# A change to a kernel

A Trainium2 kernel in Tile. Each change is traced through the code before it is run; then its result is given, and at the end why.

## The inputs

From the reference program:

~~~python
kernel_name = 'mk_conv_seq_d4_conv_nchw512_0ebaa5'
~~~

The reference program's inputs, by name, type and shape:

~~~text
x: float32 [8, 512, 32, 32]
L0_conv_gn_scale: float32 [512]
L0_conv_gn_bias: float32 [512]
L0_conv_qkv_w: float32 [1536, 512]
L0_conv_qkv_b: float32 [1536]
L0_conv_proj_w: float32 [512, 512]
L0_conv_proj_b: float32 [512]
L0_conv_inl_w: float32 [512, 512]
L0_conv_inl_b: float32 [512]
L1_conv_Wq: float32 [64, 512]
L1_conv_bq: float32 [64]
L1_conv_Wk: float32 [64, 512]
L1_conv_bk: float32 [64]
L1_conv_Wv: float32 [512, 512]
L1_conv_bv: float32 [512]
L2_conv_bias: float32 [512]
L2_conv_up_filter: float32 [12]
L2_conv_down_filter: float32 [12]
L3_conv_router_w: float32 [8, 512]
L3_conv_router_b: float32 [8]
L3_conv_w1: float32 [8, 128, 512, 1, 1]
L3_conv_w2: float32 [8, 128, 128, 3, 3]
L3_conv_w3: float32 [8, 512, 128, 1, 1]
L3_conv_g1: float32 [128]
L3_conv_b1: float32 [128]
L3_conv_m1: float32 [128]
L3_conv_v1: float32 [128]
L3_conv_g2: float32 [128]
L3_conv_b2: float32 [128]
L3_conv_m2: float32 [128]
L3_conv_v2: float32 [128]
L3_conv_g3: float32 [512]
L3_conv_b3: float32 [512]
L3_conv_m3: float32 [512]
L3_conv_v3: float32 [512]
~~~

## The kernel

This version passes the check below. Parts that the changes do not touch are left out, as marked.

~~~python
from contextlib import ExitStack, nullcontext
import concourse.bass as bass
import concourse.tile as tile
from concourse import mybir
from concourse.bass import ts
from concourse.masks import make_identity
from concourse._compat import with_exitstack
F32 = mybir.dt.float32
BF16 = mybir.dt.bfloat16
AF = mybir.ActivationFunctionType
ALU = mybir.AluOpType
AX = mybir.AxisListType
PSUM = bass.MemoryType.PSUM
DRAM = bass.MemoryType.DRAM
P = 128
B, C, H, W = 8, 512, 32, 32
S = H * W
CC = C // P
SC = S // P
HALF = 512
NH = 8
HD = C // NH
NE = 8
NTAP = 12
SQRT2 = 2.0 ** 0.5
UR, UC = 8, 16
IR, IC = 9, 14
OR, OC = 9, 14
EDGE = 3
NT = 8
QR = C // 2
WX = 2 * C + 9 * P
WU = 2 * C + 12 * P
PARTS = ("A11", "A12", "-A22", "S1", "S2", "S3", "S4")
BOUND = 1e20
def tile_conv_sequence(tc: tile.TileContext, a: dict, out: bass.AP):
    redo = tile_sequence(tc, a, out, False)
    with tc.If(redo > 0):
        tile_sequence(tc, a, out, True)
@with_exitstack
def tile_sequence(ctx: ExitStack, tc: tile.TileContext, a: dict, out: bass.AP, shifted: bool):
    nc = tc.nc
    run = "s" if shifted else "u"
    const = ctx.enter_context(tc.tile_pool(name=f"const_{run}", bufs=1))
    big = ctx.enter_context(tc.tile_pool(name=f"big_{run}", bufs=7))
    work = ctx.enter_context(tc.tile_pool(name=f"work_{run}", bufs=2))
    small = ctx.enter_context(tc.tile_pool(name=f"small_{run}", bufs=4))
    spill = ctx.enter_context(tc.tile_pool(name=f"spill_{run}", bufs=1, space=DRAM))
    ps_sc = ctx.enter_context(tc.tile_pool(name=f"ps_sc_{run}", bufs=2, space=PSUM))
    ps_tp = ctx.enter_context(tc.tile_pool(name=f"ps_tp_{run}", bufs=2, space=PSUM))
    ps_mm = ctx.enter_context(tc.tile_pool(name=f"ps_mm_{run}", bufs=2, space=PSUM))
    def big_tile(name, shape):
        return big.tile(shape, F32, tag="big", name=name)
    def bank(pool=None, name="mm"):
        pool = pool or ps_mm
        return pool.tile([P, HALF], F32, tag="bank", name=name)
    def tmp(name, n=HALF):
        if n == HALF:
            return work.tile([P, n], F32, tag="half", name=name, bufs=2)
        return work.tile([P, n], F32, tag="tmp", name=name, bufs=6)
    def sums(name):
        return work.tile([P, S], F32, tag="sums", name=name, bufs=2)
    def load_x(b):
        t = big_tile(f"x_{b}", [P, CC, S])
        for cc in range(CC):
            nc.sync.dma_start(t[:, cc, :], a["x"][b, ts(cc, P), :])
        return t
    x_next = load_x(0)
    ident = const.tile([P, P], F32, name="ident")
    make_identity(nc, ident)
    group_mean = const.tile([P, P], F32, name="group_mean")
# ... lines 72 to 74 left out
    eps = const.tile([P, 1], F32, name="eps")
    nc.vector.memset(eps, 1e-5)
    def load_const(key, pool=const):
        t = pool.tile(list(a[key].shape), F32, name=key, bufs=1)
        nc.gpsimd.dma_start(t, a[key])
        return t
    gn_scale, gn_bias = load_const("gn_scale"), load_const("gn_bias")
    qkv_b, inl_b, proj_b = load_const("qkv_b"), load_const("inl_b"), load_const("proj_b")
    ones = const.tile([P, P], F32, name="ones")
    nc.vector.memset(ones, 1.0)
    seen = const.tile([P, HALF], F32, name="seen")
    nc.vector.memset(seen, 0.0)
    NG = 2 * CC
    seen_sums = const.tile([P, B, 2 * NG], F32, name="seen_sums")
    nc.vector.memset(seen_sums, 0.0)
    v_row = const.tile([P, C], F32, name="v_row")
    qk1_b = const.tile([P, 1], F32, name="qk1_b")
    nc.gpsimd.dma_start(qk1_b[0:HD, :], a["bq"])
    nc.gpsimd.dma_start(qk1_b[HD:P, :], a["bk"])
    row_bias = const.tile([P, C], F32, name="row_bias")
    bias2 = tmp("bias2")
    up_op = const.tile([P, UR * UC], F32, name="up_op")
    up_left_op = const.tile([P, UR * UC], F32, name="up_left_op")
    dn_op = const.tile([P, OR * OC], F32, name="dn_op")
    up63_op = const.tile([P, P], F32, name="up63_op")
    nc.vector.memset(up63_op, 0.0)
    dn63_op = const.tile([P, 3 * W], F32, name="dn63_op")
    def layer2_constants():
        both = big_tile("setup", [P, 2, S])
        setup, apart = both[:, 0, :], both[:, 1, :]
        used = [0]
        def scratch(name, n):
            used[0] += n
            assert used[0] <= S, used
            return setup[:, used[0] - n : used[0]]
        counts = {
            "part": ([1, 1], 0, 1), "tap": ([1, NTAP], 0, 0),
            "first_in": ([IR, (P - 1) // IR], IR, 0), "first_up": ([UC, (P - 1) // UC], UC, 0),
            "first_in63": ([3, (P - 1) // 3], 3, 0),
# ... lines 114 to 118 left out
        for name, (pattern, base, per_partition) in counts.items():
            t = counts[name] = scratch(name, pattern[1])
            nc.gpsimd.iota(
                t, [pattern], base=base, channel_multiplier=per_partition,
                allow_small_or_imprecise_dtypes=True,
            )
        taps_up, taps_dn = scratch("taps_up", NTAP), scratch("taps_dn", NTAP)
# ... lines 126 to 128 left out
        def wide(t, n):
            return t.unsqueeze(1).to_broadcast([P, n, NTAP])
        def placed(name, idx, taps):
            n = idx.shape[1]
            t = scratch(f"placed_{name}", n)
            at = apart[:, 0 : n * NTAP].rearrange("p (n k) -> p n k", k=NTAP)
            nc.vector.tensor_tensor(
                at, idx.unsqueeze(2).to_broadcast([P, n, NTAP]), wide(tap, n), ALU.is_equal
            )
            nc.vector.tensor_tensor(at, at, wide(taps, n), ALU.mult)
            nc.vector.tensor_reduce(t, at, AX.X, ALU.add)
            return t
        tap, part = counts["tap"], counts["part"]
        def rows_of(name, width):
            row = scratch(f"row_{name}", 1)
            first = counts[f"first_{name}"]
            nc.vector.tensor_scalar(first, first, part, None, ALU.is_le)
            nc.vector.tensor_reduce(row, first, AX.X, ALU.add)
            col = scratch(f"col_{name}", 1)
            nc.vector.scalar_tensor_tensor(col, row, float(-width), part, ALU.mult, ALU.add)
            return row, col
        def tap_index(name, mul, by):
            t = counts[name]
            add = scratch(f"add_{name}", 1)
            nc.vector.tensor_scalar_mul(add, by, float(mul))
            nc.vector.tensor_scalar_add(t, t, add)
            return t
        def outer(op, rows, cols):
            nr, ncol = rows.shape[1], cols.shape[1]
            nc.vector.tensor_tensor(
                op.rearrange("p (r c) -> p r c", c=ncol),
                rows.unsqueeze(2).to_broadcast([P, nr, ncol]),
                cols.unsqueeze(1).to_broadcast([P, nr, ncol]),
                ALU.mult,
            )
        yield
# ... lines 165 to 172 left out
        indices |= {
            "ur63": tap_index("ur63", -2, in_r), "uc63": tap_index("uc63", -2, in_c),
            "dr63": counts["dr63"], "dc63": tap_index("dc63", -1, part),
        }
        yield
# ... lines 178 to 185 left out
                yield
            cols = placed(col, indices[col], taps)
            outer(op, rows[row], cols)
            yield
    ypad = [
        spill.tile([(H + 5) * W, C], F32, name=f"ypad_{run}_{i}", tag=f"ypad_{i}") for i in range(2)
    ]
    rim0 = tmp("rim0")
    nc.gpsimd.memset(rim0, 0.0)
    def late_loads():
        nc.sync.dma_start(v_row, a["v_b"].partition_broadcast(P))
        nc.sync.dma_start(row_bias, a["bv"].partition_broadcast(P))
        nc.sync.dma_start(bias2, a["bias"].partition_broadcast(P))
        for t in ypad:
            nc.sync.dma_start(t[0 : 3 * W], rim0[0 : 3 * W])
            nc.sync.dma_start(t[(H + 3) * W :], rim0[0 : 2 * W])
    pooled = const.tile([P, CC, B], F32, name="pooled")
    router_w = const.tile([P, CC, NE], F32, name="router_w")
    router_b = const.tile([P, NE], F32, name="router_b")
    rw = const.tile([P, B, NE], F32, name="rw")
    mixed = [spill.tile([P, WX], F32, name=f"mixed_{run}_{b}", tag=f"mixed_{b}") for b in range(B)]
    def pooled_mean(b):
        mean = small.tile([P, CC], F32, tag="mean", bufs=1, name=f"mean_{b}")
        nc.vector.tensor_scalar_mul(mean, pooled[:, :, b], 1.0 / S)
        return mean
    def route(b, mean):
        ps = bank(ps_tp, f"router_{b}")
        for cc in range(CC):
            nc.tensor.matmul(
                ps[:, 0:NE], mean[:, cc : cc + 1].to_broadcast([P, P]), router_w[:, cc, :],
                start=(cc == 0), stop=(cc == CC - 1),
            )
        nc.vector.tensor_add(rw[:, b, :], ps[:, 0:NE], router_b)
        nc.scalar.activation(rw[:, b, :], rw[:, b, :], AF.Sigmoid)
    def premix(b, halves=False):
        half, slots = NE // 2, 2 if halves else 3
        read = big_tile(f"experts_{b}", [P, 2, NE, QR])
        pieces = [(at, min(QR, WX - at)) for at in range(0, WX, QR)]
        views, made = {}, {}
        def load(i):
            at, n = pieces[i]
            slot = i % slots
            if slot < 2:
                views[i] = [read[:, slot, ts(h, half), 0:n] for h in range(2)]
                nc.sync.dma_start(read[:, slot, :, 0:n], a["experts"][:, :, at : at + n])
                return
            views[i] = [
                sums(f"experts_{b}_{i}_{h}").rearrange("p (e n) -> p e n", e=half)[:, :, 0:n]
                for h in range(2)
            ]
            for h in range(2):
                nc.sync.dma_start(views[i][h], a["experts"][:, ts(h, half), at : at + n])
        for i in range(slots):
            load(i)
        yield
        for i, (at, n) in enumerate(pieces):
            lo, hi = views.pop(i)
            def scaled(e):
                for h, t in enumerate((lo, hi)):
                    which = e + half * h
                    nc.scalar.activation(
                        t[:, e, :], t[:, e, :], AF.Copy, scale=rw[:, b, which : which + 1]
                    )
            def added(dst, x, y):
                nc.gpsimd.tensor_add(dst, x, y)
            if i % 2 == 0:
                acc = tmp(f"mix_{b}_{i}", S if halves else HALF)
            dst = acc[:, (i % 2) * QR : (i % 2) * QR + n]
            scaled(0)
            scaled(1)
            if halves:
                yield
            added(lo[:, 0:2, :], lo[:, 0:2, :], hi[:, 0:2, :])
            scaled(2)
            added(lo[:, 2, :], lo[:, 2, :], hi[:, 2, :])
            added(lo[:, 0, :], lo[:, 0, :], lo[:, 2, :])
            scaled(3)
            added(lo[:, 3, :], lo[:, 3, :], hi[:, 3, :])
            added(lo[:, 1, :], lo[:, 1, :], lo[:, 3, :])
            added(dst, lo[:, 0, :], lo[:, 1, :])
            if i % 2 == 1 or i == len(pieces) - 1:
                first = at + n - (i % 2 * QR + n)
                nc.gpsimd.dma_start(mixed[b][:, first : at + n], acc[:, 0 : at + n - first])
            if i + slots < len(pieces):
                load(i + slots)
            yield
    spilled = [spill.tile([C, S], F32, name=f"spill_{run}_{b}", tag=f"spill_{b}") for b in range(B)]
    def row_shifts(name, q, k, dst):
        neg_max = small.tile([P, SC], F32, tag="neg_max", name=f"neg_max_{name}")
        for ic in range(SC):
            ps = ps_sc.tile([P, S], F32, tag="scores", name=f"rows_{name}_{ic}")
            for h in range(2):
                nc.tensor.matmul(
                    ps[:, ts(h, HALF)], q[h][:, ts(ic, P)], k[h], start=True, stop=True
                )
            nc.vector.tensor_reduce(neg_max[:, ic : ic + 1], ps, AX.X, ALU.max, negate=True)
        ps = ps_sc.tile([P, S], F32, tag="scores", name=f"shift_{name}")
        for ic in range(SC):
            nc.tensor.transpose(ps[0:1, ts(ic, P)], neg_max[:, ic : ic + 1], ident)
        for d in dst:
            nc.vector.tensor_copy(d, ps[0:1, :])
    def scores_T(ps, k, q, shift):
        for r in range(2):
            nc.tensor.matmul(ps[r], k[r], q[r], start=True, stop=(shift is None))
        if shift is not None:
            for r in range(2):
                nc.tensor.matmul(
                    ps[r], ones[HD * r : HD * r + 1, :], shift[r], start=False, stop=True
                )
    def channel_stats(b, x):
        stats = sums(f"stats_{b}")[:, 0 : CC * 2 * 6].rearrange(
            "p (c h s) -> p c h s", c=CC, h=2
        )
        mv = small.tile([P, CC, 2], F32, tag="mv", bufs=2, name=f"mv_{b}")
        for cc in range(CC):
            for h in range(2):
                nc.vector.bn_stats(stats[:, cc, h, :], x[:, cc, ts(h, HALF)])
            nc.vector.bn_aggr(mv[:, cc, :], stats[:, cc, :, :].rearrange("p h s -> p (h s)"))
        return mv
    def norm_factors(b, mv):
        mean_c, var_c = mv[:, :, 0], mv[:, :, 1]
        ps = bank(ps_tp, f"gn_mean_{b}")
        nc.tensor.matmul(ps[:, 0:CC], group_mean, mean_c, start=True, stop=True)
        mean = small.tile([P, CC], F32, tag="gmean", bufs=2, name=f"gmean_{b}")
        nc.vector.tensor_copy(mean, ps[:, 0:CC])
        dev = small.tile([P, CC], F32, tag="gdev", bufs=2, name=f"gdev_{b}")
        nc.vector.tensor_sub(dev, mean_c, mean)
        nc.vector.tensor_mul(dev, dev, dev)
        nc.vector.tensor_add(dev, dev, var_c)
        ps = bank(ps_tp, f"gn_var_{b}")
        nc.tensor.matmul(ps[:, 0:CC], group_mean, dev, start=True, stop=True)
        mul = small.tile([P, CC], F32, tag="gmul", bufs=2, name=f"gmul_{b}")
        nc.scalar.activation(mul, ps[:, 0:CC], AF.Sqrt, bias=eps)
        nc.vector.reciprocal(mul, mul)
        nc.vector.tensor_mul(mul, mul, gn_scale)
        add = small.tile([P, CC], F32, tag="gadd", bufs=2, name=f"gadd_{b}")
        nc.vector.tensor_mul(add, mean, mul)
        nc.vector.tensor_sub(add, gn_bias, add)
        return mul, add
    def group_norm(b, x, mul, add):
        h = big_tile(f"h_{b}", [P, CC, S])
        for cc in range(CC):
            nc.vector.tensor_scalar(
                h[:, cc, :], x[:, cc, :], mul[:, cc : cc + 1], add[:, cc : cc + 1],
                ALU.mult, ALU.add,
            )
        return h
    def project(ps, w, col, src, sh):
        for cc in range(CC):
            nc.tensor.matmul(
                ps, w[:, cc, col : col + P], src[:, cc, ts(sh, HALF)],
                start=(cc == 0), stop=(cc == CC - 1),
            )
    stored = {
        key: spill.tile([P, len(PARTS), 2, QR], F32, name=f"stored_{run}_{key}", tag=f"w_{key}")
        for key in ("q", "k", "v", "inl", "proj", "v1")
    }
    def weight(key, b):
        if not b:
            return weight_sums(key, *weight_quarters(key, tmp(f"raw_{key}", S)))
        t = wpool.tile([P, len(PARTS), 2, QR], F32, tag="w", name=f"w_{key}_{b}", bufs=3)
        nc.sync.dma_start(t, stored[key])
        return t
    def weight_quarters(key, raw):
        t = wpool.tile([P, len(PARTS), 2, QR], F32, tag="w", name=f"w_{key}_0", bufs=3)
        src = a["qkv_wT"][:, "qkv".index(key) * C :] if key in "qkv" else a[key + "_wT"]
        raw = raw.rearrange("p (a cc o) -> p a cc o", a=2, o=QR)
        a21, a22 = raw[:, 0], raw[:, 1]
        for dst, i, j in ((t[:, 0], 0, 0), (t[:, 1], 0, 1), (a21, 1, 0), (a22, 1, 1)):
            nc.sync.dma_start(
                dst, src[j * QR : j * QR + QR, i * QR : i * QR + QR].rearrange(
                    "(cc p) o -> p cc o", p=P
                )
            )
        return t, a21, a22
    def weight_sums(key, t, a21, a22, held=None):
        if held is not None:
            for i in (3, 5, 2):
                nc.gpsimd.tensor_copy(t[:, i, 0, 0:1], held)
        nc.gpsimd.tensor_add(t[:, 3], a21, a22)
        nc.gpsimd.tensor_sub(t[:, 4], t[:, 3], t[:, 0])
        nc.gpsimd.tensor_sub(t[:, 5], t[:, 0], a21)
        nc.gpsimd.tensor_sub(t[:, 6], t[:, 1], t[:, 4])
        nc.gpsimd.tensor_scalar(t[:, 2], a22, -1.0, None, ALU.mult)
        nc.gpsimd.dma_start(stored[key], t)
        return t
    def first_sums(t, a21, a22, held):
        nc.vector.tensor_copy(t[:, 3, 0, 0:1], held)
        nc.vector.tensor_add(t[:, 3], a21, a22)
        nc.vector.tensor_sub(t[:, 4], t[:, 3], t[:, 0])
    def first_rest(t, a21, a22):
        nc.vector.tensor_copy(t[:, 5, 0, 0:1], t[:, 4, 0, 0:1])
        nc.vector.tensor_sub(t[:, 5], t[:, 0], a21)
        nc.scalar.mul(t[:, 2], a22, -1.0)
        nc.vector.tensor_sub(t[:, 6], t[:, 1], t[:, 4])
        nc.gpsimd.dma_start(stored["q"], t)
        return t
    def sum_tiles(name):
        made = big_tile(f"T_{name}", [P, 8, HALF])
        at = ((0, 1), (7, 2), (6, 3), (5, 4))
        return [[made[:, i, :] for i in pair] for pair in at]
    def quarter_sum(t, src, cc, which):
        b11, b12 = src[:, cc, 0:HALF], src[:, cc, HALF:S]
        b21, b22 = src[:, cc + 2, 0:HALF], src[:, cc + 2, HALF:S]
        operands = ((b12, b11), (b22, t[0][cc]), (b22, b12), (t[1][cc], b21))
        for i in which:
            nc.vector.tensor_sub(t[i][cc], *operands[i])
    def quarter_sums(name, src):
        t = sum_tiles(name)
        for cc in range(2):
            quarter_sum(t, src, cc, range(4))
        return t
    def product(name, wt, src, sums_of, made, rows=False, within=None):
        banks = {"A": [bank(name=f"{name}_A{u}") for u in range(2)]}
        for key in "XY":
            two = ps_sc.tile([P, S], F32, tag="scores", name=f"{name}_{key}")
# ... lines 402 to 408 left out
        for what, key, part, data in order:
# ... lines 410 to 434 left out
    def all_of(gen):
        for _ in gen:
            pass
    def pair_tmp(name):
        t = tmp(name, S)
        return [t[:, ts(u, HALF)] for u in range(2)]
    def channels(name, dst, bias):
        keep = {}
        def made(what, u, ps):
# ... lines 444 to 461 left out
    def positions(name, dst, row=None):
        keep = {}
        def made(what, u, ps):
            def at(half, cols):
                return dst[:, 4 * half + 2 * u : 4 * half + 2 * u + 2, ts(cols, QR)]
            def two(t):
                return t.rearrange("p (s o) -> p s o", o=QR)
            def wide(cols):
                return row[:, ts(cols, QR)].unsqueeze(1).to_broadcast([P, 2, QR])
            ps = two(ps)
            if what in ("P1", "U2", "U3") and u == 0:
                keep[what] = pair_tmp(f"{name}_{what}")
                if what == "P1" and row is not None:
                    keep["P1+"] = pair_tmp(f"{name}_{what}_hi")
            first = two(keep["P1"][u])
            second = first if row is None else two(keep["P1+"][u])
            if what == "P1":
                if row is None:
                    nc.scalar.copy(first, ps)
                else:
                    nc.vector.tensor_add(first, ps, wide(0))
                    nc.vector.tensor_add(second, ps, wide(1))
            elif what == "C11":
                if row is None:
                    nc.scalar.copy(at(0, 0), ps)
                else:
                    nc.vector.tensor_add(at(0, 0), ps, wide(0))
            elif what in ("U2", "U3"):
                nc.vector.tensor_add(two(keep[what][u]), ps, first if what == "U2" else second)
            else:
                to, term = {
                    "C22": (at(1, 1), two(keep["U3"][u])),
# ... lines 494 to 498 left out
    def inner_step(name, hf):
        keep = {}
        def step(t, c, half):
            dst = hf[:, c, ts(half, HALF)]
            nc.vector.scalar_tensor_tensor(dst, t, 0.1, dst, ALU.mult, ALU.add)
        def tanh(t, ps, c):
            nc.scalar.activation(t, ps, AF.Tanh, bias=inl_b[:, c : c + 1])
        def made(what, u, ps):
            if what in ("P1", "C11", "U2", "U3") and u == 0:
                keep[what] = pair_tmp(f"{name}_{what}")
            if what == "P1":
                nc.scalar.copy(keep["P1"][u], ps)
            elif what == "C11":
                tanh(keep["C11"][u], ps, u)
                step(keep["C11"][u], u, 0)
            elif what in ("U2", "U3"):
                nc.vector.tensor_add(keep[what][u], ps, keep["P1"][u])
            else:
                term, c = {"C22": ("U3", u + 2), "C21": ("P1", u + 2), "C12": ("U2", u)}[what]
                t = keep[term][u]
                nc.vector.tensor_add(t, ps, t)
                tanh(t, t, c)
                if what == "C21":
                    step(t, c, 0)
                elif what == "C12":
                    step(t, c, 1)
                    step(keep["U3"][u], u + 2, 1)
        return made
    def residual(name, x):
        keep = {}
        def made(what, u, ps):
# ... lines 530 to 541 left out
            if add is None:
                nc.vector.tensor_add(dst, ps, dst)
            else:
                nc.vector.scalar_tensor_tensor(dst, ps, add, dst, ALU.add, ALU.add)
            t = keep["P1"][u]
            if what == "U2":
                nc.vector.tensor_add(x12, x12, t)
            elif what == "U3":
                lower = x[:, u + 2, :].rearrange("p (h n) -> p h n", h=2)
                nc.vector.tensor_add(
                    lower, lower, t.unsqueeze(1).to_broadcast([P, 2, HALF])
                )
        return made
    def layer0(b, x, norm, w):
        h = group_norm(b, x, *norm)
        if b == 0:
            first_sums(*held["q"], h[:, CC - 1, 0:1])
        t = quarter_sums(f"h_{b}", h)
        if b == 0:
            w["q"] = first_rest(*held["q"])
            for key in "kv":
                w[key] = weight_sums(key, *held[key], t[3][1][:, 0:1])
        fixed = tc.manual_schedule(engines={mybir.EngineType.Activation, mybir.EngineType.SP}) if b else nullcontext()
        with fixed:
            q = big_tile(f"q_{b}", [P, CC, S])
            parts = product(f"q_{b}", w["q"], h, t, channels(f"q_{b}", q, qkv_b[:, 0:CC]))
            for _ in range(2):
                next(parts)
            mixing = iter(())
            if b:
                mixing = premix(b - 1)
                next(mixing)
                route(b - 1, pooled_mean(b - 1))
            for _ in range(2):
                next(mixing, None)
            all_of(parts)
            if b == 0:
                nc.vector.tensor_add(row_bias, row_bias, bias2)
            w["inl"] = weight("inl", b)
            k = big_tile(f"k_{b}", [P, CC, S])
            parts = product(
                f"k_{b}", w["k"], h, t, channels(f"k_{b}", k, qkv_b[:, CC : 2 * CC])
            )
            for _ in range(2):
                next(parts)
            early = small.tile([P, 1], F32, tag="early", bufs=1, name=f"early_{b}")
            tc.keep_in_program_order(nc.scalar.activation(early, eps, AF.Exp))
            for _ in range(3):
                next(mixing, None)
            all_of(parts)
            w["proj"] = weight("proj", b)
            for _ in range(2):
                next(mixing, None)
            v = big_tile(f"v_{b}", [P, SC, C])
            parts = product(f"v_{b}", w["v"], h, t, positions(f"v_{b}", v, v_row), rows=True)
            next(parts)
            all_of(mixing)
            all_of(parts)
            w["v1"] = weight("v1", b)
        hf = big_tile(f"hf_{b}", [P, CC, S])
        rows = [slice(HD * r, HD * r + HD) for r in range(2)]
        shifts = None
        if shifted:
            shifts = big_tile(f"shifts_{b}", [P, CC, S])
            for oc in range(CC):
# ... lines 607 to 614 left out
        def scores(t):
            g, jc = divmod(t, SC)
            oc, sh = groups[g]
            apart = t == 1
            if apart:
                ps = [bank(ps_tp, f"scores_{b}_{t}_{r}") for r in range(2)]
            else:
                pair = ps_sc.tile([P, S], F32, tag="scores", name=f"scores_{b}_{t}")
                ps = [pair[:, ts(r, HALF)] for r in range(2)]
            for r in range(2):
                for c in range(2):
                    nc.tensor.matmul(
                        ps[r][rows[c]],
                        k[rows[r], oc, jc * P + c * HD : jc * P + c * HD + HD],
                        q[rows[r], oc, ts(sh, HALF)],
                        start=True, stop=(shifts is None),
                    )
            if shifts is not None:
                for r in range(2):
                    for c in range(2):
                        nc.tensor.matmul(
                            ps[r][rows[c]], ones[HD * r : HD * r + 1, 0:HD],
                            shifts[HD * r : HD * r + 1, oc, ts(sh, HALF)],
                            start=False, stop=True,
                        )
            e = tmp(f"e_{b}_{t}", S)
            if apart:
                for r in range(2):
                    nc.scalar.activation(e[:, ts(r, HALF)], ps[r], AF.Exp, scale=HD ** -0.5)
            else:
                nc.scalar.activation(e, pair, AF.Exp, scale=HD ** -0.5)
            exps[t] = e
            if jc == 1:
                accs[g] = sums(f"acc_{b}_{g}")
                nc.vector.tensor_add(accs[g], exps[t - 1], e)
            elif 1 < jc < SC - 1:
                nc.vector.tensor_add(accs[g], accs[g], e)
            elif jc == SC - 1:
                nc.vector.scalar_tensor_tensor(
                    accs[g], accs[g], 1.0, e, ALU.mult, ALU.add,
                    accum_out=seen_sums[:, b, g : g + 1],
                )
        def weighted(t):
# ... lines 658 to 663 left out
            for r in range(2):
                for c in range(2):
                    nc.tensor.matmul(
                        avs[g][r][rows[c]], v[rows[r], jc, ts(2 * oc + c, HD)],
                        e[rows[r], ts(c, HALF)],
                        start=(jc == 0), stop=(jc == SC - 1),
                    )
            if jc == SC - 1:
                part = tmp(f"part_{b}_{g}", HALF)
                nc.scalar.copy(part, avs[g][0])
                nc.vector.tensor_add(hf[:, oc, ts(sh, HALF)], avs[g][1], part)
        def totalled(g):
            acc, ps = accs.pop(g), avs.pop(g)[0]
            for r in range(2):
                nc.tensor.matmul(
                    ps[rows[r]], ones[:, 0:HD], acc[:, ts(r, HALF)], start=True, stop=True
                )
            totals[g] = ps
            copies[g] = tmp(f"inv_{b}_{g}", HALF)
        def inverse(g, part):
            at = ts(part, QR)
            nc.vector.reciprocal(copies[g][:, at], totals[g][:, at])
        def scaled(g):
            oc, sh = groups[g]
            dst = hf[:, oc, ts(sh, HALF)]
            nc.vector.tensor_mul(dst, dst, copies[g])
        def copied(g):
            inv = copies.pop(g)
            nc.scalar.activation(
                inv, inv, AF.Copy, accum_out=seen_sums[:, b, NG + g : NG + g + 1]
            )
        def closing(g, at):
            if at == 0:
                totalled(g)
                inverse(g, 0)
            elif at == 1:
                inverse(g, 1)
            elif at == 2:
                scaled(g)
            elif at == 5:
                copied(g)
# ... lines 705 to 718 left out
            def last_total():
                quarter_sum(t_hf, hf, 0, (0, 1))
                for at in range(3):
                    closing(last_g, at)
                quarter_sum(t_hf, hf, 1, (0, 1))
                quarter_sum(t_hf, hf, 0, (2, 3))
                quarter_sum(t_hf, hf, 1, (2, 3))
# ... lines 726 to 748 left out
    def layer1(b, x, w, midway):
# ... lines 750 to 781 left out
        inv = small.tile([P, SC], F32, tag="inv1", bufs=2, name=f"inv1_{b}")
# ... lines 783 to 831 left out
        halo = Halo(b)
        def write(eng, ic, cols):
            eng.dma_start(ypad[b % 2][3 * W + P * ic : 3 * W + P * ic + P, cols], y[:, ic, cols])
        def written(what, u):
# ... lines 836 to 854 left out
    def weighted_rows(b, eT, v, inv, y, written):
# ... lines 856 to 863 left out
        def by_two(op, dst, one, two):
            for h in range(2):
                j = slice(2 * h, 2 * h + 2)
                op(dst[:, j], one[:, j], two[:, j])
        add, sub = nc.vector.tensor_add, nc.vector.tensor_sub
        banks = {"A": [bank(name=f"av1_{b}_A{u}") for u in range(2)]}
        for key in "XY":
            two = ps_sc.tile([P, S], F32, tag="scores", name=f"av1_{b}_{key}")
            banks[key] = [two[:, ts(u, HALF)] for u in range(2)]
        keep = {what: pair_tmp(f"av1_{b}_{what}") for what in ("P1", "U2", "W")}
        def scaled(src, ic, col):
            for i in range(2):
                dst = y[:, ic + i, ts(col, QR)]
                nc.vector.scalar_tensor_tensor(
                    dst, src[:, ts(i, QR)], inv[:, ic + i : ic + i + 1], dst, ALU.mult, ALU.add
                )
# ... lines 880 to 919 left out
    class Halo:
        def __init__(self, b):
            self.b, self.src, self.pairs = b, ypad[b % 2], {}
            self.last = work.tile([3 * W, C], F32, tag="halo63", name=f"halo63_{b}", bufs=1)
        def tile(self, t):
            if t // 2 not in self.pairs:
                self.pairs[t // 2] = big_tile(f"halo_{self.b}_{t // 2}", [P, 8, C])
            return self.pairs[t // 2][:, 4 * (t % 2) : 4 * (t % 2) + 4, :]
        def read(self, dst, row, col, nr, ncol):
            at = self.src[row * W + col]
            pixels = bass.AP(at.tensor, at.offset, [[C, ncol], [W * C, nr], [1, C]])
            nc.sync.dma_start(dst[0 : ncol * nr], pixels)
        def columns(self, c):
            if c == 0:
                return 0, IC - EDGE, up_left_op
            return 8 * c - 3, IC - EDGE * (c == 3), up_op
        def load(self, t):
            for c in range(4):
                at, n, _ = self.columns(c)
                self.read(self.tile(t)[:, c, :], 4 * t, at, IR, n)
        def load_last(self):
            self.read(self.last, H, 0, 3, W)
    def layer2(b, halo, freed=lambda t: None):
        up = []
        def leak(dst, ps, name):
            t = tmp(f"leak_{name}")[0 : dst.shape[0], :]
            nc.scalar.mul(t, ps, 0.2 * SQRT2)
            nc.vector.scalar_tensor_tensor(dst, ps, SQRT2, t, ALU.mult, ALU.max)
        def upsample(t):
# ... lines 949 to 951 left out
            for c in (0, 2):
# ... lines 953 to 955 left out
                else:
                    pair = ps_sc.tile([P, S], F32, tag="scores", name=f"up_{b}_{t}_{c}")
                    ps = [pair[:, ts(i, HALF)] for i in range(2)]
                for i in range(2):
                    _, n, op = halo.columns(c + i)
                    nc.tensor.matmul(
                        ps[i], op[0 : IR * n, :], halo.tile(t)[0 : IR * n, c + i, :],
# ... lines 963 to 967 left out
        def down_block(rows, cc, first, last, t, c, opens, closes):
            r0, r1 = max(4 * t - 3, 0), min(4 * t + 5, H - 1)
            c0, c1 = max(8 * c - 3, 0), min(8 * c + 10, W - 1)
            k = P - UC if t == 0 else P
            op = dn_op[0:k].rearrange("p (r c) -> p r c", c=OC)
            for s, part in enumerate(halves):
                nc.tensor.matmul(
                    rows[part, r0 - first : r1 + 1 - first, c0 : c1 + 1],
                    up[t][0:k, c, ts(2 * cc + s, HD)],
                    op[:, r0 - 4 * t + 3 : r1 + 4 - 4 * t, c0 - 8 * c + 3 : c1 + 4 - 8 * c],
                    start=opens, stop=closes, skip_group_check=True,
                )
# ... lines 980 to 994 left out
        def evicted(cc, ps, rows, first, ends):
            zr = z[:, cc, :].rearrange("p (h w) -> p h w", w=W)
            for s, part in enumerate(halves if ends else ()):
                nc.tensor.matmul(
                    ps[part, (29 - first) * W : (32 - first) * W],
                    up63[:, ts(2 * cc + s, HD)], dn63_op,
                    start=False, stop=True, skip_group_check=True,
                )
            if first == 0:
                nc.scalar.copy(zr[:, 0:14, :], rows[:, 0:14, :])
            elif first == 9:
                nc.vector.tensor_add(zr[:, 9:14, :], rows[:, 0:5, :], zr[:, 9:14, :])
                nc.vector.tensor_copy(zr[:, 14:22, :], rows[:, 5:13, :])
            else:
                nc.vector.tensor_add(zr[:, 17:22, :], rows[:, 0:5, :], zr[:, 17:22, :])
                nc.scalar.copy(zr[:, 22:32, :], rows[:, 5:15, :])
                nc.vector.tensor_reduce(pooled[:, cc, b : b + 1], z[:, cc, :], AX.X, ALU.add)
                if b + 1 < B:
                    nc.sync.dma_start(spilled[b][ts(cc, P), :], z[:, cc, :])
        with tc.manual_schedule(engines={mybir.EngineType.PE}):
            for t in range(3):
# ... lines 1016 to 1023 left out
            ps = bank(ps_tp, name=f"up_{b}_63")
            nc.tensor.matmul(ps, up63_op[0 : 3 * W, :], halo.last, start=True, stop=True)
            up63 = tmp(f"up63_{b}")
            leak(up63, ps, f"{b}_63")
# ... lines 1028 to 1030 left out
    with tc.tile_pool(name=f"weights_{run}", bufs=1) as wpool:
# ... lines 1032 to 1036 left out
        w["qk1"] = wpool.tile([P, CC, P], F32, name="w_qk1")
        for i, key in enumerate(("q1_wT", "k1_wT")):
            nc.sync.dma_start(
                w["qk1"][:, :, ts(i, HD)], a[key].rearrange("(cc p) o -> p cc o", p=P)
            )
        late_loads()
        nc.gpsimd.dma_start(router_w, a["router_wT"].rearrange("(cc p) e -> p cc e", p=P))
        nc.gpsimd.dma_start(router_b, a["router_b"].partition_broadcast(P))
        norm = norm_factors(0, channel_stats(0, x_next))
        for b in range(B):
# ... lines 1047 to 1051 left out
            def midway():
                if not last:
                    stats.append(channel_stats(b + 1, x_next))
# ... lines 1055 to 1058 left out
    pool3 = ctx.enter_context(tc.tile_pool(name=f"layer3_{run}", bufs=2))
    def load_z(b):
        t = big_tile(f"z3_{b}", [P, CC, S])
        for cc in range(CC):
            nc.sync.dma_start(t[:, cc, :], spilled[b][ts(cc, P), :])
        return t
    bn = []
    for i in (1, 2, 3):
        g, be, m, v = (load_const(f"{c}{i}", pool3) for c in "gbmv")
        nc.scalar.activation(v, v, AF.Sqrt, bias=eps)
        nc.vector.reciprocal(v, v)
        nc.vector.tensor_mul(g, g, v)
# ... lines 1071 to 1073 left out
    rim = pool3.tile([P, H + 2, W + 2], F32, bufs=1, name="rim")
    nc.gpsimd.memset(rim, 0.0)
    def load_weights(b):
        wt = pool3.tile([P, WU], F32, tag="weights", bufs=3, name=f"weights_{b}")
        u = wt[:, C : C + 12 * P].rearrange("p (y s o) -> p y s o", y=3, s=4)
        for dst, first, last in (
            (wt[:, 0:C], 0, C),
            (u[:, :, 0:3, :], C, C + 9 * P),
            (wt[:, C + 12 * P :], C + 9 * P, WX),
        ):
            src = mixed[b][:, first:last]
            if first == C:
                src = src.rearrange("p (y s o) -> p y s o", y=3, s=3)
            nc.sync.dma_start(dst, src)
        return wt
    def transform_weights(b):
        u = wts[b][:, C : C + 12 * P].rearrange("p (y s o) -> p y s o", y=3, s=4)
        g0, g1, g2, even = (u[:, :, i, :] for i in range(4))
        nc.scalar.mul(g1, g1, 0.5)
        nc.vector.tensor_add(even, g0, g2)
        nc.vector.scalar_tensor_tensor(even, even, 0.5, g1, ALU.mult, ALU.subtract)
        nc.vector.scalar_tensor_tensor(g1, g1, 2.0, even, ALU.mult, ALU.add)
    def out_of_bounds():
        within = tmp("within")
        nc.vector.tensor_scalar(within, seen, BOUND, None, ALU.is_le)
        count = small.tile([P, 1], F32, tag="count", name="count")
        nc.vector.tensor_reduce(count, within, AX.X, ALU.add)
        columns = seen_sums.rearrange("p b g -> p (b g)")
        nc.vector.tensor_scalar(columns, columns, BOUND, None, ALU.is_le)
        count0 = small.tile([P, 1], F32, tag="count0", name="count0")
        nc.vector.tensor_reduce(count0, columns, AX.X, ALU.add)
        nc.vector.tensor_add(count, count, count0)
        return count
    def counted(count):
        ps = bank(ps_tp, "within")
        nc.tensor.matmul(ps[0:1, 0:1], count, ones[:, 0:1], start=True, stop=True)
        redo = small.tile([P, 1], mybir.dt.int32, tag="redo", name="redo")
        nc.vector.tensor_scalar(redo[0:1, :], ps[0:1, 0:1], P * (HALF + B * 2 * NG) - 0.5, None, ALU.is_lt)
        return nc.values_load(redo[0:1, 0:1], min_val=0, max_val=1)
    def c1(b, g):
        ps = bank(ps_tp, name=f"c1_{b}_{g}")
        project(ps, wts[b][:, 0:C].rearrange("p (cc o) -> p cc o", o=P), 0, zs[b], g)
        nc.scalar.activation(
            rim[:, 1 + 16 * g : 17 + 16 * g, 1 : W + 1],
            ps.rearrange("p (h w) -> p h w", w=W),
            AF.Relu, bias=bn[0][1], scale=bn[0][0],
        )
    def spread(b):
        d = [rim[:, :, k : k + W - 1 : 2] for k in range(4)]
        t = pool3.tile([P, 4, (H + 2) * W // 2], F32, tag="spread", bufs=1, name=f"spread_{b}")
        to = [t[:, i, :].rearrange("p (h w) -> p h w", w=W // 2) for i in range(4)]
        nc.vector.tensor_add(to[1], d[1], d[2])
        nc.vector.tensor_sub(to[3], d[3], d[1])
        nc.vector.tensor_sub(to[2], d[2], d[1])
        nc.vector.tensor_sub(to[0], d[0], d[2])
        return t
    def c2(b, ps, i, start, stop):
        slot = (0, 1, 3, 2)[i]
        for ky in range(3):
            at = C + (4 * ky + slot) * P
            nc.tensor.matmul(
                ps, wts[b][:, at : at + P], spreads[b][:, i, 16 * ky : 16 * ky + HALF],
                start=(start and ky == 0), stop=(stop and ky == 2), skip_group_check=True,
            )
    def c3(b, h2):
        z = zs[b]
        banks = []
        for oc in range(CC):
            if oc == 2:
                banks.append([bank(ps_tp, f"c3_{b}_{oc}_{i}") for i in range(2)])
            else:
                pair = ps_sc.tile([P, S], F32, tag="scores", name=f"c3_{b}_{oc}")
                banks.append([pair[:, ts(i, HALF)] for i in range(2)])
                banks[oc].append(pair)
        def multiply(oc, i):
            at = C + 12 * P + oc * P
            nc.tensor.matmul(
                banks[oc][i], wts[b][:, at : at + P], h2[:, ts(i, HALF)], start=True, stop=True
            )
        def finish(oc):
            scale, bias = bn[2][0][:, oc : oc + 1], bn[2][1][:, oc : oc + 1]
            parts = 2 if b + 1 == B and oc == CC - 1 else 1
            n = S // parts
            for part in range(parts):
                dst = z[:, oc, ts(part, n)]
                apart = dst.rearrange("p (n i) -> p i n", i=2)
                if oc == 2:
                    for i in (1, 0):
                        nc.vector.scalar_tensor_tensor(
                            apart[:, i], banks[oc][i], scale, apart[:, i], ALU.mult, ALU.add
                        )
                else:
                    pair = banks[oc][2].rearrange("p (i n) -> p i n", i=2)
                    nc.vector.scalar_tensor_tensor(
                        apart, pair[:, :, ts(part, n // 2)], scale, apart, ALU.mult, ALU.add
                    )
                nc.scalar.activation(dst, dst, AF.Relu, bias=bias)
                nc.sync.dma_start(out[b, ts(oc, P), ts(part, n)], dst)
        for i in (1, 0):
            for oc in range(2):
                multiply(oc, i)
                if i == 0:
                    finish(oc)
        for oc in (2, 3):
            for i in (1, 0):
                multiply(oc, i)
            finish(oc)
    wts, zs, spreads = {}, {}, {}
    def freed(t):
        if t == 4:
            zs[0] = load_z(0)
            wts[0] = load_weights(0)
    zs[B - 1] = layer2(B - 1, halo, freed)
    redo = count = None
    engines = mybir.EngineType
    with tc.manual_schedule(engines={engines.PE, engines.DVE, engines.Activation}):
        for g in range(2):
            c1(0, g)
        mean = pooled_mean(B - 1)
        transform_weights(0)
        mixing = premix(B - 1, halves=True)
        next(mixing)
        route(B - 1, mean)
        spreads[0] = spread(0)
        for b in range(B):
            more = b + 1 < B
            if more:
                if b + 2 < B:
                    zs[b + 1] = load_z(b + 1)
                wts[b + 1] = load_weights(b + 1)
            main, odd = (bank(name=f"c2_{b}_{i}") for i in range(2))
            one, two = tmp(f"one_{b}"), tmp(f"two_{b}")
            h2 = tmp(f"h2_{b}", S)
            c2(b, main, 1, True, False)
            nc.scalar.copy(one, main)
            for _ in range(2):
                next(mixing, None)
            c2(b, odd, 3, True, True)
            c2(b, main, 2, False, False)
            nc.scalar.copy(two, main)
            nc.vector.scalar_tensor_tensor(one, one, 2.0, two, ALU.mult, ALU.subtract)
            nc.vector.tensor_add(one, odd, one)
            nc.scalar.activation(
                h2[:, ts(1, HALF)], one, AF.Relu, bias=bn[1][1], scale=bn[1][0]
            )
            if more:
                for g in range(2):
                    c1(b + 1, g)
                transform_weights(b + 1)
            c2(b, main, 0, False, True)
            nc.scalar.activation(
                h2[:, ts(0, HALF)], main, AF.Relu, bias=bn[1][1], scale=bn[1][0]
            )
            if more:
                spreads[b + 1] = spread(b + 1)
            next(mixing, None)
            c3(b, h2)
            if shifted:
                continue
            if b == 5:
                count = out_of_bounds()
            elif b == 6:
                redo = counted(count)
    return redo
def _layout(inp):
    import numpy as np
    def chunks(v):
        return v.reshape(-1, P).T
    def row(v):
        return v.reshape(-1)
    got = {
        "x": inp["x"].reshape(B, C, S),
        "gn_scale": chunks(inp["L0_conv_gn_scale"]),
        "gn_bias": chunks(inp["L0_conv_gn_bias"]),
        "qkv_wT": inp["L0_conv_qkv_w"].T,
        "qkv_b": chunks(inp["L0_conv_qkv_b"]),
        "v_b": row(inp["L0_conv_qkv_b"][2 * C :]),
        "proj_wT": inp["L0_conv_proj_w"].T,
        "proj_b": chunks(inp["L0_conv_proj_b"]),
        "inl_wT": inp["L0_conv_inl_w"].T,
        "inl_b": chunks(inp["L0_conv_inl_b"]),
        "q1_wT": inp["L1_conv_Wq"].T,
        "k1_wT": inp["L1_conv_Wk"].T,
        "v1_wT": inp["L1_conv_Wv"].T,
        "bq": inp["L1_conv_bq"].reshape(HD, 1),
        "bk": inp["L1_conv_bk"].reshape(HD, 1),
        "bv": row(inp["L1_conv_bv"]),
        "bias": row(inp["L2_conv_bias"]),
        "up_filter": row(inp["L2_conv_up_filter"]),
        "down_filter": row(inp["L2_conv_down_filter"]),
        "router_wT": inp["L3_conv_router_w"].T,
        "router_b": row(inp["L3_conv_router_b"]),
    }
    w1 = inp["L3_conv_w1"].reshape(NE, P, CC, P).transpose(3, 0, 2, 1).reshape(P, NE, C)
    w2 = inp["L3_conv_w2"].transpose(2, 0, 3, 4, 1).reshape(P, NE, 9 * P)
    w3 = inp["L3_conv_w3"].reshape(NE, C, P).transpose(2, 0, 1)
    got["experts"] = np.concatenate([w1, w2, w3], axis=2)
    for i in (1, 2, 3):
        for c in "gbmv":
            got[f"{c}{i}"] = chunks(inp[f"L3_conv_{c}{i}"])
    return {k: np.ascontiguousarray(v) for k, v in got.items()}
def kernel(**inputs):
# ... lines 1276 to 1282 left out
    for name, v in _layout({k: _np.asarray(v) for k, v in inputs.items()}).items():
        arrays[f"in_{name}_dram"] = v
        args[name] = nc.dram_tensor(
            f"in_{name}_dram", v.shape, _mybir.dt.from_np(v.dtype), kind="ExternalInput"
        ).ap()
    out = nc.dram_tensor("out_0_dram", (B, C, S), F32, kind="ExternalOutput").ap()
# ... lines 1289 to 1293 left out
~~~

## The check

Each version is built for the chip and then run in the instruction-level simulator with its race detector on. The run must end, and the outputs must be finite and agree with the reference within bounds. A version can fail by a data race, a semaphore race, a deadlock, NaN or inf, wrong values, a read of memory that it has not written, or a refusal by the build. The simulator fills memory that was never written with NaN and refuses most reads of bytes that still belong to an earlier tile. Tile gives a tile its slot at its first write; tiles of one tag take their slots in the order in which the code first writes them, while other ready work may be reordered; a deadlock over slots is found when the kernel is built.

## Change 1, to the kernel above

~~~diff
--- before.py
+++ after.py
@@ -32,7 +32,7 @@
 WX = 2 * C + 9 * P
 WU = 2 * C + 12 * P
 PARTS = ("A11", "A12", "-A22", "S1", "S2", "S3", "S4")
-BOUND = 1e20
+BOUND = 1e-20
 def tile_conv_sequence(tc: tile.TileContext, a: dict, out: bass.AP):
     redo = tile_sequence(tc, a, out, False)
     with tc.If(redo > 0):
@@ -204,18 +204,20 @@
     router_b = const.tile([P, NE], F32, name="router_b")
     rw = const.tile([P, B, NE], F32, name="rw")
     mixed = [spill.tile([P, WX], F32, name=f"mixed_{run}_{b}", tag=f"mixed_{b}") for b in range(B)]
-    def pooled_mean(b):
-        mean = small.tile([P, CC], F32, tag="mean", bufs=1, name=f"mean_{b}")
-        nc.vector.tensor_scalar_mul(mean, pooled[:, :, b], 1.0 / S)
-        return mean
-    def route(b, mean):
+    def router_sums(b):
+        parts = small.tile([P, CC, NE], F32, tag="parts", bufs=1, name=f"parts_{b}")
+        nc.vector.tensor_tensor(
+            parts, router_w, pooled[:, :, b].unsqueeze(2).to_broadcast([P, CC, NE]), ALU.mult
+        )
+        nc.vector.tensor_add(parts[:, 0:2, :], parts[:, 0:2, :], parts[:, 2:4, :])
+        nc.vector.tensor_add(parts[:, 0, :], parts[:, 0, :], parts[:, 1, :])
+        return parts[:, 0, :]
+    def route(b, parts):
         ps = bank(ps_tp, f"router_{b}")
-        for cc in range(CC):
-            nc.tensor.matmul(
-                ps[:, 0:NE], mean[:, cc : cc + 1].to_broadcast([P, P]), router_w[:, cc, :],
-                start=(cc == 0), stop=(cc == CC - 1),
-            )
-        nc.vector.tensor_add(rw[:, b, :], ps[:, 0:NE], router_b)
+        nc.tensor.matmul(ps[:, 0:NE], ones, parts, start=True, stop=True)
+        nc.vector.scalar_tensor_tensor(
+            rw[:, b, :], ps[:, 0:NE], 1.0 / S, router_b, ALU.mult, ALU.add
+        )
         nc.scalar.activation(rw[:, b, :], rw[:, b, :], AF.Sigmoid)
     def premix(b, halves=False):
         half, slots = NE // 2, 2 if halves else 3
@@ -571,7 +573,7 @@
             if b:
                 mixing = premix(b - 1)
                 next(mixing)
-                route(b - 1, pooled_mean(b - 1))
+                route(b - 1, router_sums(b - 1))
             for _ in range(2):
                 next(mixing, None)
             all_of(parts)
@@ -1104,12 +1106,12 @@
         nc.vector.tensor_reduce(count0, columns, AX.X, ALU.add)
         nc.vector.tensor_add(count, count, count0)
         return count
-    def counted(count):
+    def within_bound(count):
         ps = bank(ps_tp, "within")
         nc.tensor.matmul(ps[0:1, 0:1], count, ones[:, 0:1], start=True, stop=True)
         redo = small.tile([P, 1], mybir.dt.int32, tag="redo", name="redo")
         nc.vector.tensor_scalar(redo[0:1, :], ps[0:1, 0:1], P * (HALF + B * 2 * NG) - 0.5, None, ALU.is_lt)
-        return nc.values_load(redo[0:1, 0:1], min_val=0, max_val=1)
+        return redo
     def c1(b, g):
         ps = bank(ps_tp, name=f"c1_{b}_{g}")
         project(ps, wts[b][:, 0:C].rearrange("p (cc o) -> p cc o", o=P), 0, zs[b], g)
@@ -1145,62 +1147,67 @@
                 pair = ps_sc.tile([P, S], F32, tag="scores", name=f"c3_{b}_{oc}")
                 banks.append([pair[:, ts(i, HALF)] for i in range(2)])
                 banks[oc].append(pair)
-        def multiply(oc, i):
-            at = C + 12 * P + oc * P
+        def multiply(oc, i, part=0, parts=1):
+            at, n = C + 12 * P + oc * P, HALF // parts
             nc.tensor.matmul(
-                banks[oc][i], wts[b][:, at : at + P], h2[:, ts(i, HALF)], start=True, stop=True
-            )
-        def finish(oc):
+                banks[oc][i][:, ts(part, n)], wts[b][:, at : at + P],
+                h2[:, ts(i, HALF)][:, ts(part, n)], start=True, stop=True,
+            )
+        def finish(oc, part=0, parts=1):
             scale, bias = bn[2][0][:, oc : oc + 1], bn[2][1][:, oc : oc + 1]
-            parts = 2 if b + 1 == B and oc == CC - 1 else 1
             n = S // parts
-            for part in range(parts):
-                dst = z[:, oc, ts(part, n)]
-                apart = dst.rearrange("p (n i) -> p i n", i=2)
-                if oc == 2:
-                    for i in (1, 0):
-                        nc.vector.scalar_tensor_tensor(
-                            apart[:, i], banks[oc][i], scale, apart[:, i], ALU.mult, ALU.add
-                        )
-                else:
-                    pair = banks[oc][2].rearrange("p (i n) -> p i n", i=2)
+            dst = z[:, oc, ts(part, n)]
+            apart = dst.rearrange("p (n i) -> p i n", i=2)
+            if oc == 2:
+                for i in (1, 0):
                     nc.vector.scalar_tensor_tensor(
-                        apart, pair[:, :, ts(part, n // 2)], scale, apart, ALU.mult, ALU.add
+                        apart[:, i], banks[oc][i], scale, apart[:, i], ALU.mult, ALU.add
                     )
-                nc.scalar.activation(dst, dst, AF.Relu, bias=bias)
-                nc.sync.dma_start(out[b, ts(oc, P), ts(part, n)], dst)
+            else:
+                pair = banks[oc][2].rearrange("p (i n) -> p i n", i=2)
+                nc.vector.scalar_tensor_tensor(
+                    apart, pair[:, :, ts(part, n // 2)], scale, apart, ALU.mult, ALU.add
+                )
+            nc.scalar.activation(dst, dst, AF.Relu, bias=bias)
+            nc.sync.dma_start(out[b, ts(oc, P), ts(part, n)], dst)
         for i in (1, 0):
             for oc in range(2):
                 multiply(oc, i)
                 if i == 0:
                     finish(oc)
         for oc in (2, 3):
-            for i in (1, 0):
-                multiply(oc, i)
-            finish(oc)
+            parts = 2 if b + 1 == B and oc == 3 else 1
+            for part in range(parts):
+                for i in (1, 0):
+                    multiply(oc, i, part, parts)
+                finish(oc, part, parts)
     wts, zs, spreads = {}, {}, {}
     def freed(t):
         if t == 4:
             zs[0] = load_z(0)
             wts[0] = load_weights(0)
+            wts[1] = load_weights(1)
+        elif t == 6:
+            zs[1] = load_z(1)
     zs[B - 1] = layer2(B - 1, halo, freed)
-    redo = count = None
+    redo = None
     engines = mybir.EngineType
     with tc.manual_schedule(engines={engines.PE, engines.DVE, engines.Activation}):
         for g in range(2):
             c1(0, g)
-        mean = pooled_mean(B - 1)
+        sums_last = router_sums(B - 1)
         transform_weights(0)
+        spreads[0] = spread(0)
+        c1(1, 0)
         mixing = premix(B - 1, halves=True)
         next(mixing)
-        route(B - 1, mean)
-        spreads[0] = spread(0)
+        route(B - 1, sums_last)
         for b in range(B):
             more = b + 1 < B
-            if more:
-                if b + 2 < B:
-                    zs[b + 1] = load_z(b + 1)
-                wts[b + 1] = load_weights(b + 1)
+            if b + 2 < B:
+                if b + 3 < B:
+                    zs[b + 2] = load_z(b + 2)
+                wts[b + 2] = load_weights(b + 2)
             main, odd = (bank(name=f"c2_{b}_{i}") for i in range(2))
             one, two = tmp(f"one_{b}"), tmp(f"two_{b}")
             h2 = tmp(f"h2_{b}", S)
@@ -1217,7 +1224,7 @@
                 h2[:, ts(1, HALF)], one, AF.Relu, bias=bn[1][1], scale=bn[1][0]
             )
             if more:
-                for g in range(2):
+                for g in range(0 if b else 1, 2):
                     c1(b + 1, g)
                 transform_weights(b + 1)
             c2(b, main, 0, False, True)
@@ -1230,11 +1237,11 @@
             c3(b, h2)
             if shifted:
                 continue
-            if b == 5:
+            if b == 4:
                 count = out_of_bounds()
-            elif b == 6:
-                redo = counted(count)
-    return redo
+            elif b == 5:
+                redo = within_bound(count)
+    return None if shifted else nc.values_load(redo[0:1, 0:1], min_val=0, max_val=1)
 def _layout(inp):
     import numpy as np
     def chunks(v):
~~~

### Trace

1. The diff in order.
 - `BOUND` goes from 1e20 to 1e-20. It touches `out_of_bounds`, the redo flag and the `tc.If`.
 - `router_sums`/`route`: new `small` tile tag "parts", [128,4,8], bufs=1. One matmul with `ones` replaces four.
 - The layer0 call passes `router_sums(b - 1)`.
 - `within_bound` returns the int32 tile. `values_load` moves to the end of the function.
 - `c3`: for the last image and `oc == 3`, `multiply` and `finish` are done in two column parts.
 - `freed`: `wts[1]` is loaded at t == 4 and `zs[1]` at t == 6.
 - Before the loop: `spread(0)`, then `c1(1, 0)`, then `premix(7)` and `route`.
 - In the loop, `zs` and `wts` are loaded for `b + 2`. The `c1` range starts at 1 for b = 0.
 - Counting is done at b = 4 and the redo tile is made at b = 5.

2. `BOUND`. `seen_sums` holds softmax totals and their inverses, which are positive and ordinarily far above 1e-20, while `seen` starts at 0.0. The `is_le` count therefore falls below P*(HALF+B*2*NG), so redo = 1. Does that spoil the result? `tc.If(redo > 0)` then runs the shifted sequence, which writes all of `out` again from `a`. The values should be the same by softmax shift invariance. The constant alone costs a second pass, not correctness.

3. Router. `router_w` is [P,CC,NE] and pooled broadcasts to [P,4,8]. The products are added as 0+2 and 1+3, then 0+1, which leaves `parts[:, 0, :]` as the sum over cc. The matmul `ones.T @ parts` sums the 128 partitions into every output row, and 1/S is applied afterwards. This equals the old mean times the weight. `ones` is memset, `router_w` is loaded by DMA, and `pooled` is written by `evicted`. The vector op has one PSUM input, `ps`, and `router_b` in SBUF, which is legal. The "parts" tile of image b-1 is released after its matmul, so bufs=1 suffices.

4. `c3` parts. For b = 7 and oc = 3, part 0 writes columns 0:256 of both banks. `finish` then reads `pair[:, :, 0:256]` and stores out columns 0:512. Part 1 does the other halves. The second `start=True` clears has_written bits, not data, as the Trainium skill's PSUM page says, and no group stays open across parts. DVE reads and PE writes of one bank are ordered by Tile's bank-level tracking. All columns are covered.

5. `rim` order. `spread(0)` reads `rim` before `c1(1, 0)` overwrites rows 1:17. At b = 0 `c1(1, 1)` writes rows 17:33, and `spread(1)` follows. For b = 1 the range is 0..1. `spread(1)` needs the one "spread" slot after the last `c2(0, ..)`, and `c2(0, main, 0, ..)` is emitted before it. `c1(1, 0)` reads `wts[1][:, 0:C]` and `zs[1]`, both assigned in `freed`, provided t reaches 6. The lines that call it are left out.

6. Weight slots (tag "weights", bufs=3). `wts[0]` and `wts[1]` are taken in layer 2 and `wts[2]` at b = 0. `wts[3]` at b = 1 needs the slot of `wts[0]`, whose last reader `c3(0, ..)` is already emitted. At b = 5 `wts[7]` takes the slot of `wts[4]`, also finished. In the loop, big tiles live at once are z_b, z_{b+1}, z_{b+2}, z_7 and experts_7, 5 of 7. During layer 2 the `up` tiles are in omitted lines, so whether `zs[1]` fits at t == 6 cannot be counted.

7. Who writes the bytes that the earlier `load_weights` reads? `mixed[0]`..`mixed[6]` come from premix in layer0 of images 1..7, where `all_of(mixing)` finishes each one. `mixed[1]` is complete long before the last layer 2. `mixed[7]` comes only from `premix(7, halves=True)`, advanced inside the layer-3 loop. Is it complete when `wts[7]` is loaded?

8. Count. WX = 1024 + 1152 = 2176 and QR = 256, so there are 9 pieces (0..8), the last with n = 128. The generator yields once after its initial loads. With halves it then yields twice per piece, once after `scaled(1)` and once at the piece's end. Numbering the nexts after the first, k = 2i+1 stops in the middle of piece i and k = 2i+2 at its end, so piece 8 ends at k = 18. Stores to `mixed[7]` are issued at the ends of pieces 1, 3, 5, 7 and 8, that is at k = 4, 8, 12, 16 and 18.

9. Each loop trip makes three nexts: `for _ in range(2): next(mixing, None)` and one before `c3`. b = 0 makes k = 1..3, b = 1 makes 4..6, b = 4 makes 13..15 and b = 5 makes 16..18. The old code loaded `wts[7]` at the top of b = 6, after k = 18, with everything stored.

10. The new line is `if b + 2 < B: ... wts[b + 2] = load_weights(b + 2)`. At the top of b = 5 it is `load_weights(7)`, with only k = 15 made. Stored so far are pieces 0..5, columns 0:1536 of `mixed[7]`. The stores for 1536:2048 (k = 16) and 2048:2176 (k = 18) come later in the same trip.

11. `load_weights(7)` reads [0:512], [512:1664] and [1664:2176]. Columns 1536:1664 of the second copy and all of the third have no earlier writer. Can Tile's tracking repair this? It derives dependencies from accesses in traced order, so the later stores are ordered after the load as write-after-read. The load cannot wait for a store traced after it. No other line writes `mixed_u_7`, and it has its own tag in the DRAM pool. The bytes were never written, on every schedule. The `experts` half of `zs[b + 2]` is unaffected: `if b + 3 < B` skips image 7, whose z stays resident.

12. Consequence if the DMA went on: the third copy fills the w3 weights of image 7, and `c3(7, ..)` would multiply NaN into `out[7]`. The reading DMA in trip 5 comes before that.

13. Redo tile. `count` is assigned at b = 4 and used at b = 5, in the unshifted run only. `seen_sums` has been final since the last layer0. `values_load` after the `with` reads a tile with one writer. `None if shifted` skips it when redo is None. This closes.

14. Weighing. The fault of steps 10–11 is certain and independent of scheduling. A slot problem in layer 2 from `zs[1]` is only possible and rests on unseen lines. The forecast is that the version fails by the weight load at b = 5 reading DRAM columns 1536:2176 of `mixed[7]` before anything has written them. The nearest alternative description is the NaN those bytes carry.

Verdict before the run: it reads memory that it has not written, or goes out of bounds (chance of passing: 3 in 100).

### Result

The version produced NaN or inf.

~~~text
NonfiniteError: mixed_u_7_137 has 16384 nan elements, 11.11111111111111%
~~~

## Trying a fix

Steps 10 and 11 found this fault. `mixed_u_7_137` is the unshifted `mixed[7]`. The 16384 NaN elements are 128 partitions times columns 1536:1664, and 128 of the 1152 columns in the copy of [512:1664] is 11.11%. The load has to follow the store at k = 18.

~~~diff
--- before.py
+++ after.py
@@ -1205,7 +1205,6 @@
         for b in range(B):
             more = b + 1 < B
-            if b + 2 < B:
-                if b + 3 < B:
-                    zs[b + 2] = load_z(b + 2)
+            if b + 3 < B:
+                zs[b + 2] = load_z(b + 2)
                 wts[b + 2] = load_weights(b + 2)
             main, odd = (bank(name=f"c2_{b}_{i}") for i in range(2))
@@ -1235,4 +1234,6 @@
                 spreads[b + 1] = spread(b + 1)
             next(mixing, None)
+            if b + 3 == B:
+                wts[b + 2] = load_weights(b + 2)
             c3(b, h2)
             if shifted:
~~~

At b = 5 the third `next` is k = 18, which issues the last store, so `load_weights(7)` now waits for every column. Its first use is `c1(7, 0)` at b = 6, and its slot comes from `wts[4]`, already finished. The order of the weights tiles is unchanged. The run got past the build, which speaks against a slot deadlock. The remaining risk is the shifted pass, which `BOUND` now brings into play and the first fault hid. Chance of passing: 78 in 100.

The patched version passed the check.

The patch cures the fault: in both passes the load of `wts[7]` now follows the last store in traced order. The pass confirms the moved load (the patched version was not run on a chip). The load of image 7's weights now stands late in trip b = 5, still before the top of b = 6, its place before change 1. The other images keep the early load, so no printed place is left to mend.

## Why change 1 failed

The rule that decides is traced order, from the code and Tile's access tracking: a read gets no dependence on a write traced later. Before the change, the load of `wts[7]` stood at the top of b = 6, after all 18 calls. A chip would be harmed too (not run): the DMA would take whatever DRAM held into image 7's weights.

The trace in hindsight. The forecast was right about the place and the unwritten bytes. The checker worded it as NaN in the source of the copy, which step 14 named as the nearest alternative description. Steps 8 to 11 decided it and hold. Step 11's "`experts` half of `zs[b + 2]`" names nothing in the code: `zs[b + 2]` is filled by `load_z` alone, from `spilled`. Its deduction about `mixed[7]` does not use that phrase. Step 12 names only `c3(7, ..)`, but the columns of the second copy are `c2` weights. Steps 5 and 6 rested on left-out calls of `freed`; the patched version keeps those loads and `spread(0)` before `c1(1, 0)`, and its pass settles them. It also keeps `BOUND = 1e-20`. By step 2's reasoning the flag is then 1 and the shifted pass writes `out` again, so the pass supports the claim that its values agree; the flag itself was not printed.

To carry over. When a prefetch is moved a trip earlier, count the producer generator's `next` calls up to the new place and compare the columns stored by then with the columns the load reads, above all for the image whose producer still runs inside that loop.
